# A change to a kernel

A Trainium2 kernel in raw Bass. Each change is traced through the code before it is run; then its result is given, and at the end why.

## The inputs

From the reference program:

~~~python
kernel_name = 'mk_flamingo_gated_d2_seqx_r8_7550d1'
~~~

The reference program's inputs, by name, type and shape:

~~~text
x: float32 [32, 100, 256]
ctx_512: float32 [32, 1444, 64]
g_xattn: float32 [2]
g_ffn: float32 [2]
L0_xattn_Wq: float32 [256, 256]
L0_xattn_Wkv_expand: float32 [512, 64]
L0_xattn_Wout: float32 [256, 256]
L0_ffn_router_w: float32 [8, 256]
L0_ffn_w_gate: float32 [8, 176, 256]
L0_ffn_w_up: float32 [8, 176, 256]
L0_ffn_w_down: float32 [8, 256, 176]
L1_xattn_Wq: float32 [2048, 256]
L1_xattn_w_kc_q: float32 [16, 128, 192]
L1_xattn_w_kc_kv: float32 [16, 128, 64]
L1_xattn_W_qr: float32 [16, 192, 64]
L1_xattn_W_kr: float32 [16, 64, 64]
L1_xattn_Wo: float32 [256, 2048]
L1_ffn_w1: float32 [1024, 256]
L1_ffn_b1: float32 [1024]
L1_ffn_gamma: float32 [1024]
L1_ffn_beta: float32 [1024]
L1_ffn_w2: float32 [256, 1024]
L1_ffn_b2: float32 [256]
~~~

## The kernel

This version passes the check below. Parts that the changes do not touch are left out, as marked.

~~~python
from contextlib import ExitStack
import concourse.bass as bass
from concourse import mybir
F32 = mybir.dt.float32
F32R = mybir.dt.float32r
BF16 = mybir.dt.bfloat16
U32 = mybir.dt.uint32
ALU = mybir.AluOpType
ACT = mybir.ActivationFunctionType
AX = mybir.AxisListType
B, S, D = 32, 100, 256
LK, DL = 1444, 64
G = 4
NG = B // G
T = G * S
KT = D // 128
H = 16
HD = D // H
E, I = 8, 176
# ... lines 20 to 22 left out
HALF = CQ // 2
NT = 12
KP = 121
CH = 2
CQS = H * S // CH
QT = [128] * 6 + [32]
F = 1024
EPS = 1e-5
PRIMED = 1
ROUND = 12582912.0
def keys_of(r):
    return KP if r < 4 else KP - 1
# ... lines 35 to 65 left out
        sb = lambda n, s, d=F32: ctx.enter_context(nc.sbuf_tensor(n, s, d))
        ps = lambda n, s, d=F32: ctx.enter_context(nc.psum_tensor(n, s, d))
        def count(name):
            counters.append(sem(name))
            return counters[-1]
# ... lines 71 to 95 left out
        s_ps = ps("a_s_ps", [128, 4, 512])
        p_ps = ps("a_p_ps", [128, 2, 512])
        o_ps = ps("a_o_ps", [128, 512])
# ... lines 99 to 104 left out
        s_ready, max_ready, diff_ready = count("a_s_ready"), count("a_max_ready"), count("a_diff_ready")
        prob_ready, pt_ready, pt_copied, pv_done = count("a_prob_ready"), count("a_pt_ready"), count("a_pt_copied"), count("a_pv_done")
        rden_ready, cn_ready, ct_ready, ct_copied = count("a_rden_ready"), count("a_cn_ready"), count("a_ct_ready"), count("a_ct_copied")
        f_ready, x_added = count("a_f_ready"), count("a_x_added")
# ... lines 109 to 212 left out
                    def add_x(b):
                        v.wait_ge(f_ready, PRIMED + it * G + b + 1)
                        v.scalar_tensor_tensor(xg(b), f_ps[0:S, 0:D], m.tg[0:S, 0:1], xg(b), ALU.mult, ALU.add).then_inc(x_added, 1)
# ... lines 216 to 391 left out
def phase_moe(nc, outer, sem, io, m):
    counters = []
    with ExitStack() as ctx:
        sb = lambda n, s, d=F32: ctx.enter_context(nc.sbuf_tensor(n, s, d))
        ps = lambda n, s, d=F32: ctx.enter_context(nc.psum_tensor(n, s, d))
        def count(name):
            counters.append(sem(name))
            return counters[-1]
# ... lines 400 to 432 left out
        x_added = count("b_x_added")
# ... lines 434 to 436 left out
        with nc.Block() as block:
# ... lines 438 to 603 left out
            def _(pe):
                parts = ((0, 0), (0, 1), (1, 0))
                def turn_rows(it):
                    pe.wait_ge(xn_ready, PRIMED + (it + 1) * G)
                    for k in range(KT):
                        for j in range(G):
                            mm = pe.transpose(gu_ps[:, 1, k, j * S:(j + 1) * S], xn[:, j, k * 128:(k + 1) * 128], m.ident[0:S, 0:S])
                        mm.then_inc(xt_ps_ready, 1)
# ... lines 612 to 674 left out
def phase_l1_weights(nc, outer, sem, io, m):
    with ExitStack() as ctx:
        sb = lambda n, s, d=F32: ctx.enter_context(nc.sbuf_tensor(n, s, d))
        ps = lambda n, s, d=F32: ctx.enter_context(nc.psum_tensor(n, s, d))
# ... lines 679 to 686 left out
        with nc.Block() as block:
# ... lines 688 to 728 left out
            def _(a):
                for h in range(H):
                    a.wait_ge(m_mm, h + 1)
                    src = b_ps[0:HALF, h % 2, 0:2 * DL].rearrange("p (i d) -> p i d", i=2)
                    a.activation(m.mqk[:, :, h, :], src, ACT.Copy).then_inc(m_out, 1)
                for hh in range(H // 2):
                    a.wait_ge(c_mm, hh + 1)
                    a.activation(m.cvo[:, hh, :], b_ps[:, 2 + hh % 2, 0:D], ACT.Copy).then_inc(c_out, 1)
# ... lines 737 to 743 stand in the diff
    with ExitStack() as ctx:
        counters = []
        sb = lambda n, s, d=F32: ctx.enter_context(nc.sbuf_tensor(n, s, d))
        ps = lambda n, s, d=F32: ctx.enter_context(nc.psum_tensor(n, s, d))
        def count(name):
            counters.append(sem(name))
            return counters[-1]
        qcos, qsin = sb("c_qcos", [HALF, 2, S]), sb("c_qsin", [HALF, 2, S])
        kcos, ksin = sb("c_kcos", [KP, NT, DL]), sb("c_ksin", [KP, NT, DL])
# ... lines 753 to 755 left out
        rc, rs, rot = sb("c_rc", [HALF, 2, T]), sb("c_rs", [HALF, 2, T]), sb("c_rot", [HALF, 4, 2, T])
        q1 = sb("c_q1", [128, G, CH * CQS], F32R)
        q2 = sb("c_q2", [65, G, CH * CQS], F32R)
        kv, kva = sb("c_kv", [KP, NT, DL]), sb("c_kva", [KP, NT, DL])
        val, ones = sb("c_val", [KP, 2, NT, DL]), sb("c_ones", [KP, 32])
# ... lines 761 to 774 stand in the diff
        xt_ps_ready, split_hi, xt_ready = count("c_xt_ps_ready"), count("c_split_hi"), count("c_xt_ready")
        wide_ready, roped, rot_ready = count("c_wide_ready"), count("c_roped"), count("c_rot_ready")
        q_ps_ready, q1_ready, q2_ready = count("c_q_ps_ready"), count("c_q1_ready"), count("c_q2_ready")
        kv_loaded, kv_roped, kva_ready = sem("c_kv_loaded"), count("c_kv_roped"), count("c_kva_ready")
        v_ready = count("c_v_ready")
# ... lines 780 to 818 stand in the diff
        with nc.Block() as block:
            @block.sync
            def _(sp):
                for c in counters:
                    sp.sem_inc(c, PRIMED)
# ... lines 824 to 827 left out
                def load_keys(b):
                    src = io["ctx_512"][bass.ds(b, 1)].rearrange("b l d -> (b l) d")
                    main = src[0:NT * 120].rearrange("(p r) d -> p r d", r=NT)
                    sp.dma_start(kv[0:120], main).then_inc(kv_loaded, 16)
# ... lines 832 to 838 stand in the diff
                    sp.dma_start(io["den"].rearrange("(p f) -> p f", p=S), rden[:]).then_inc(rdb_row, 16)
                    sp.wait_ge(rdb_row, 16 * (ch + 1))
# ... lines 841 to 850 stand in the diff
                    sp.sem_inc(m.carrier, 1)
                    sp.dma_start(io["spill"][bass.ds(b, 1)].rearrange("b s d -> (b s) d"), xr[:, j, :]).then_inc(x_stored, 16)
                    sp.wait_ge(x_stored, 16 * (b + 1))
                    sp.sem_inc(m.carrier, 1)
                    if more:
                        load_residual(b + G, j)
                def head(gi, prev):
# ... lines 858 to 883 stand in the diff
                sp.dma_start(kcos[:], io["kcos"]).then_inc(t_loaded, 16)
                sp.dma_start(ksin[:], io["ksin"]).then_inc(t_loaded, 16)
                load_keys(0)
# ... lines 887 to 890 left out
                load_keys(1)
                head(0, False)
                with sp.Fori(0, NG - 1) as it:
                    group(it, True)
                    head(it + 1, True)
                group(NG - 1, False)
                spread_denominators(B * CH - 1)
                store_rows(B - 1, G - 1, False)
                sp.wait_ge(row_loaded, B * CH * NQT * 16)
                sp.wait_ge(kv_loaded, B * 48)
                sp.wait_ge(t_loaded, 16 * 4)
                sp.wait_ge(xa_loaded, 16 * NG)
                for j in range(G):
                    sp.wait_ge(xr_loaded[j], 16 * NG)
                sp.sem_inc(m.carrier, 1)
                sp.wait_ge(x_stored, 16 * B)
                sp.sem_inc(m.carrier, 1)
            @block.gpsimd
            def _(g):
# ... lines 910 to 930 stand in the diff
                    g.wait_ge(k1_hi, PRIMED + (b + 1) * 3)
                    g.sem_inc(m.carrier, 1)
                    g.tensor_copy(k2[j % 2][0:DL, :], k1[j % 2][0:DL, :]).then_inc(k2_ready, 1)
                def head(gi):
                    for i in range(H):
                        n = gi * H + i
                        if i >= 4:
                            g.wait_ge(q_ps_ready, PRIMED + gi * (H // 2) + i // 2 - 1)
                        for a in range(2):
                            g.wait_ge(roped, PRIMED + 4 * n + 2 * (a + 1))
# ... lines 941 to 960 stand in the diff
                    group(it, True)
                    head(it + 1)
                group(NG - 1, False)
            @block.vector
            def _(v):
# ... lines 966 to 979 left out
                def split_keys(b, j):
                    for k in range(3):
                        cols = slice(k * 4 * KP, (k + 1) * 4 * KP)
                        v.wait_ge(k1_hi, PRIMED + b * 3 + k + 1)
                        v.tensor_tensor(k1[j % 2][DL:128, cols], m_ps[0:DL, k, 0:4 * KP], k1[j % 2][0:DL, cols].bitcast(F32),
                                        ALU.subtract).then_inc(k1_ready, 1)
                def reduce_max(ch, c, t):
                    n = QT[t]
                    v.wait_ge(maxs_ready, PRIMED + ch * NQT + t + 1)
                    v.tensor_reduce(mneg[0:n, c, t:t + 1], m_ps[0:n, :, 0:4 * KP], AX.XY, ALU.max, negate=True).then_inc(mneg_ready, 1)
                def invert(ch):
                    v.wait_ge(den_loaded, 64 * (ch + 1))
                    v.reciprocal(rden[:], den[:]).then_inc(rden_ready, 1)
                def normalise(ch, c):
                    v.wait_ge(rdb_loaded, 32 * (ch + 1))
                    v.tensor_tensor(ct[:, c, :], onum[:], rdb[:], ALU.mult).then_inc(ct_ready, 1)
                def add_x(b, j, n):
# ... lines 997 to 1010 stand in the diff
                        for a in range(2):
                            if i >= 1:
                                v.wait_ge(rot_ready, PRIMED + 2 * n - 1 + a)
                            for dst, tab, half in ((rc, qcos, a), (rs, qsin, 1 - a)):
                                v.tensor_tensor(dst[:, a, :].rearrange("p (b s) -> p b s", b=G),
                                                wide_bank(i, half)[0:HALF, 0:T].rearrange("p (b s) -> p b s", b=G),
# ... lines 1017 to 1054 stand in the diff
                    v.memset(k2[i][DL:DL + 1, :].bitcast(F32), 1.0).then_inc(consts, 1)
                v.memset(ones[:], 1.0).then_inc(consts, 1)
# ... lines 1057 to 1060 left out
                head(0, False)
                with v.Fori(0, NG - 1) as it:
# ... lines 1063 to 1068 stand in the diff
                v.wait_ge(x_added, PRIMED + B)
            @block.scalar
            def _(a):
                def copy_queries(gi, pair):
                    a.wait_ge(q_ps_ready, PRIMED + gi * (H // 2) + pair + 1)
                    a.sem_inc(m.carrier, 1)
# ... lines 1075 to 1081 stand in the diff
                        a.activation(k1[j % 2][0:DL, k * 4 * KP:(k + 1) * 4 * KP], m_ps[0:DL, k, 0:4 * KP], ACT.Copy).then_inc(k1_hi, 1)
                def drain(ch):
# ... lines 1084 to 1120 stand in the diff
                    pe.wait_ge(xn_ready, PRIMED + (n + 1) * G)
                    for k in range(KT):
                        for j in range(G):
                            mm = pe.transpose(m_ps[:, k, j * S:(j + 1) * S], xa[:, j, k * 128:(k + 1) * 128], m.ident[0:S, 0:S])
                        mm.then_inc(xt_ps_ready, 1)
                def turn_keys(b, j):
                    pe.wait_ge(kva_ready, PRIMED + (b + 1) * 2)
                    pe.sem_inc(m.carrier, 1)
                    for k in range(3):
                        for r in range(4 * k, 4 * k + 4):
                            mm = pe.transpose(m_ps[0:DL, k, (r - 4 * k) * KP:(r - 4 * k + 1) * KP], kva[:, r, :], m.ident[0:KP, 0:KP])
# ... lines 1132 to 1147 stand in the diff
                        mm = pe.matmul(m_ps[0:S, 2, 0:D], ct[:, hh // 4, (hh % 4) * S:(hh % 4 + 1) * S], m.cvo[:, hh, :], start=(hh == 0), stop=(hh == H // 2 - 1))
                    mm.then_inc(f_ready, 1)
                def head(gi, prev):
# ... lines 1151 to 1158 stand in the diff
                                    mm = pe.matmul(wide_bank(i, a)[0:HALF, 0:T], m.a[w][:, k, HEADS[i], a * HALF:(a + 1) * HALF], xt[x][:, k, :],
                                                   start=(q == 0 and k == 0), stop=(q == 2 and k == KT - 1))
                        mm.then_inc(wide_ready, 1)
                    def absorbed(pair):
                        n = gi * (H // 2) + pair
                        pe.wait_ge(rot_ready, PRIMED + 4 * (n + 1))
                        if pair >= 1:
# ... lines 1166 to 1251 stand in the diff
                with pe.Fori(0, NG - 1) as it:
# ... lines 1253 to 1258 stand in the diff
    P = 128
    NTL = B * S // P
    CK = 5
# ... lines 1262 to 1264 left out
    with ExitStack() as ctx:
        counters = []
        sb = lambda n, s, d=F32: ctx.enter_context(nc.sbuf_tensor(n, s, d))
        ps = lambda n, s, d=F32: ctx.enter_context(nc.psum_tensor(n, s, d))
        def count(name):
            counters.append(sem(name))
            return counters[-1]
        rows = sb("d_rows", [P, NTL, D])
# ... lines 1273 to 1275 left out
        ones = sb("d_ones", [128, 128])
# ... lines 1277 to 1308 left out
        y_ready, x_added, stored, res_ready = count("d_y_ready"), count("d_x_added"), sem("d_stored"), count("d_res_ready")
# ... lines 1310 to 1312 left out
        with nc.Block() as block:
# ... lines 1314 to 1366 left out
            def _(v):
# ... lines 1368 to 1372 left out
                def rows_ahead(c):
                    tiles = slice(c * CK, (c + 1) * CK)
# ... lines 1375 to 1518 left out
            def _(pe):
                def turn_rows(c):
                    pe.wait_ge(vec, PRIMED + (c + 1) * NX)
                    for k in range(KT):
                        if c * KT + k > 0:
                            pe.wait_ge(xt_ready, PRIMED + c * KT + k)
                        for j in range(CK):
                            mm = pe.transpose(t_ps[:, 0, j * P:(j + 1) * P], xq[:, j, k * 128:(k + 1) * 128], identb[:])
                        mm.then_inc(xt_ps_ready, 1)
# ... lines 1528 to 1564 left out
def build(nc, io):
    with ExitStack() as outer:
        sb = lambda n, s, d=F32: outer.enter_context(nc.sbuf_tensor(n, s, d))
        sem = lambda n: outer.enter_context(nc.semaphore(n))
# ... lines 1569 to 1572 left out
        m.carrier = sem("wait_carrier")
        io["spill"] = nc.dram_tensor("x_spill", (B, S, D), F32, kind="Internal").ap()
        io["den"] = nc.dram_tensor("l1_denominators", (CQS,), F32, kind="Internal").ap()
# ... lines 1576 to 1607 left out
    rows = np.zeros((40, E * I), np.float32)
    for e in range(E):
        rows[e] = rows[32 + e] = row_expert == e
# ... lines 1611 to 1623 left out
def kernel(**inputs):
# ... lines 1625 to 1647 left out
    for n, v in lay.items():
        arrays[f"in_{n}"] = v
        io[n] = nc.dram_tensor(f"in_{n}", v.shape, F32, kind="ExternalInput").ap()
    io["out"] = nc.dram_tensor("out_rows", (B, S, D), F32, kind="ExternalOutput").ap()
# ... lines 1652 to 1654 left out
~~~

## The check

Each version is built for the chip and then run in the instruction-level simulator with its race detector on. The run must end, and the outputs must be finite and agree with the reference within bounds. A version can fail by a data race, a semaphore race, a deadlock, NaN or inf, wrong values, a read of memory that it has not written, or a refusal by the build. The simulator fills memory that was never written with NaN and refuses most reads of bytes that still belong to an earlier tile.

## Change 1, to the kernel above

~~~diff
--- before.py
+++ after.py
@@ -737,7 +737,8 @@
 def phase_l1_attention(nc, outer, sem, io, m):
     NQT = len(QT)
     NU = G * CH * NT
-    LAG = 2
+    NP, CP, BP = NU // 2, NT // 2, CH * NT // 2
+    ACC = CP - 1
     CT = CH * NT
     HEADS = [2 * i for i in range(H // 2)] + [2 * i + 1 for i in range(H // 2)]
     HALFQ, QUART = CQS // 2, CQS // 4
@@ -761,14 +762,13 @@
         k1 = [sb(f"c_k1{i}", [128, NT * KP], F32R) for i in range(2)]
         k2 = [sb(f"c_k2{i}", [65, NT * KP], F32R) for i in range(2)]
         mneg = sb("c_mneg", [128, 2, NQT], F32R)
-        p = sb("c_p", [KP, 3, CQS])
+        p, psum, acc = sb("c_p", [KP, 4, CQS]), sb("c_psum", [KP, 2, CQS]), sb("c_acc", [KP, CQS])
         onum, oden, rdb, ct = sb("c_onum", [128, HALFQ]), sb("c_oden", [128, QUART]), sb("c_rdb", [128, HALFQ]), sb("c_ct", [128, 2, HALFQ])
         den, rden = sb("c_den", [S, CQS // S]), sb("c_rden", [S, CQS // S])
-        s_ps = ps("c_s_ps", [128, 3, 512])
+        s_ps = ps("c_s_ps", [128, 4, 512])
         o_ps = ps("c_o_ps", [128, 512])
-        d_ps = ps("c_d_ps", [128, 512])
         m_ps = ps("c_m_ps", [128, 3, 512])
-        wide_bank = lambda i, a: (s_ps[:, 2 * (i % 2) + a, :] if (i % 2, a) != (1, 1) else o_ps[:, :])
+        wide_bank = lambda i, a: s_ps[:, 2 * (i % 2) + a, :]
         t_loaded, consts = sem("c_t_loaded"), count("c_consts")
         xa_loaded, xr_loaded, x_stored = sem("c_xa_loaded"), [sem(f"c_xr_loaded{j}") for j in range(G)], sem("c_x_stored")
         ln, rstd_ready, xn_ready = count("c_ln"), count("c_rstd_ready"), count("c_xn_ready")
@@ -780,39 +780,42 @@
         kt_ready, k1_hi, k1_ready, k2_ready = count("c_kt_ready"), count("c_k1_hi"), count("c_k1_ready"), count("c_k2_ready")
         maxs_ready, mneg_ready, row_loaded = count("c_maxs_ready"), count("c_mneg_ready"), sem("c_row_loaded")
         s_ready, exp_ready = count("c_s_ready"), count("c_exp_ready")
+        psum_ready, acc_ready, den_done, od_ready = count("c_psum_ready"), count("c_acc_ready"), count("c_den_done"), count("c_od_ready")
         pv_done, on_ready, rden_ready, ct_ready = count("c_pv_done"), count("c_on_ready"), count("c_rden_ready"), count("c_ct_ready")
         den_loaded, rdb_row, rdb_loaded = sem("c_den_loaded"), sem("c_rdb_row"), sem("c_rdb_loaded")
         f_ready, x_added = count("c_f_ready"), count("c_x_added")
         parts = ((0, 0), (0, 1), (1, 0))
-        HEAD_MAX, HEAD_PROJECT = (4, 6, 7, 9, 10, 11, 12), 5
+        HEAD_DEN, HEAD_KEYS, HEAD_PROJECT, HEAD_MAX = 1, 2, 6, (4, 7, 8, 10, 11, 12, 13)
         MAX_FIRST = len([i for i in HEAD_MAX if i < HEAD_PROJECT])
         def beside_head(i):
-            todo = []
-            if i == 1:
-                todo.append(("keys", 0))
+            if i == HEAD_DEN:
+                return ("den", -1)
+            if i == HEAD_KEYS:
+                return ("keys", 0)
             if i == HEAD_PROJECT:
-                todo.append(("project", -1))
+                return ("project", -1)
             if i in HEAD_MAX:
-                todo.append(("max", 0, 0, HEAD_MAX.index(i)))
-            return todo
-        LATER, NEXT = (0, 1, 2, 4, 5, 6, 7), (13, 14, 16, 17, 18, 20, 21)
-        def beside_tile(j, c, r):
-            at, todo = c * NT + r, []
-            if at in LATER:
-                todo.append(("max", j, 1, LATER.index(at)))
-            if at == 9 and j > 0:
-                todo.append(("project", j - 1))
-            if j + 1 < G:
-                if at == 11:
-                    todo.append(("keys", j + 1))
-                if at in NEXT:
-                    todo.append(("max", j + 1, 0, NEXT.index(at)))
-            elif at == 17:
-                todo.append(("rows",))
-            return todo
-        def tiles():
-            for u in range(NU):
-                yield u, u // CT, u // NT % CH, u % NT
+                return ("max", 0, 0, HEAD_MAX.index(i))
+            return ("none",)
+        FIRST, LATER, NEXT = (1, 2, 3, 4, 5, 6, 7), (0, 1, 3, 4, 5, 6, 7), (10, 11, 13, 15, 17, 19, 20)
+        def beside(j, slot):
+            later = LATER if j > 0 else FIRST
+            if slot in later:
+                return ("max", j, 1, later.index(slot))
+            if slot == 2 or slot == 14:
+                return ("den", (j * CH + slot // 14) - 1)
+            if slot == 9 and j > 0:
+                return ("project", j - 1)
+            if slot == 8 and j + 1 < G:
+                return ("keys", j + 1)
+            if slot in NEXT and j + 1 < G:
+                return ("max", j + 1, 0, NEXT.index(slot))
+            if slot == 17:
+                return ("rows",)
+            return ("none",)
+        def pairs():
+            for u in range(NP):
+                yield u, u // BP, u // CP % CH, u % CP
         def head_cols(i):
             h = HEADS[i]
             return slice((h % 2) * CQS + (h // 2) * S, (h % 2) * CQS + (h // 2 + 1) * S)
@@ -832,7 +835,7 @@
                     sp.dma_start(kv[120:121, 0:4, :], src[1440:1444].unsqueeze(0)).then_inc(kv_loaded, 16)
                     sp.dma_start(kv[120:121, 4:NT, :], src[1432:1440].unsqueeze(0)).then_inc(kv_loaded, 16)
                 def spread_denominators(ch):
-                    sp.wait_ge(on_ready, PRIMED + (ch + 1) * 2)
+                    sp.wait_ge(od_ready, PRIMED + ch + 1)
                     for i in range(4):
                         sp.dma_start(den[i * S // 4:(i + 1) * S // 4, :], oden[32 * i:32 * i + 1, :].rearrange("o (p f) -> o p f", p=S // 4)).then_inc(den_loaded, 16)
                     sp.wait_ge(rden_ready, PRIMED + ch + 1)
@@ -841,10 +844,10 @@
                     sp.wait_ge(ct_ready, PRIMED + ch)
                     for i in range(2):
                         sp.dma_start(rdb[i * DL:(i + 1) * DL, :], io["den"][i * HALFQ:(i + 1) * HALFQ].partition_broadcast(DL)).then_inc(rdb_loaded, 16)
-                def load_row(ch, j, c):
-                    sp.wait_ge(mneg_ready, PRIMED + (ch + 1) * NQT)
-                    sp.sem_inc(m.carrier, 1)
-                    for t in range(NQT):
+                def load_row(ch, j, c, t0, t1):
+                    for t in range(t0, t1):
+                        sp.wait_ge(mneg_ready, PRIMED + ch * NQT + t + 1)
+                        sp.sem_inc(m.carrier, 1)
                         sp.dma_start(q2[DL:DL + 1, j, c * CQS + t * 128:c * CQS + t * 128 + QT[t]].bitcast(F32), mneg[0:QT[t], c, t:t + 1].bitcast(F32)).then_inc(row_loaded, 16)
                 def store_rows(b, j, more):
                     sp.wait_ge(x_added, PRIMED + b + 1)
@@ -858,26 +861,29 @@
                     if prev:
                         spread_denominators(gi * G * CH - 1)
                         store_rows(gi * G - 1, G - 1, True)
-                    load_row(gi * G * CH, 0, 0)
+                    load_row(gi * G * CH, 0, 0, 0, NQT)
                 def group(it, more):
                     for j in range(G):
                         b = it * G + j
+                        load_row(b * CH + 1, j, 1, 0, 2)
                         if j > 0:
                             spread_denominators(b * CH - 1)
-                        load_row(b * CH + 1, j, 1)
+                        load_row(b * CH + 1, j, 1, 2, NQT)
+                        if more or j + 2 < G:
+                            sp.wait_ge(kva_ready, PRIMED + (b + 2) * 2)
+                            sp.sem_inc(m.carrier, 1)
+                            load_keys(b + 2)
                         if j > 0:
                             store_rows(b - 1, j - 1, more)
                         if j == 0 and more:
                             sp.wait_ge(xt_ps_ready, PRIMED + (it + 1) * KT)
                             sp.sem_inc(m.carrier, 1)
                             load_rows(it + 1)
+                        if j + 1 < G:
+                            load_row((b + 1) * CH, j + 1, 0, 0, 3)
                         spread_denominators(b * CH)
                         if j + 1 < G:
-                            load_row((b + 1) * CH, j + 1, 0)
-                        if more or j + 2 < G:
-                            sp.wait_ge(kva_ready, PRIMED + (b + 2) * 2)
-                            sp.sem_inc(m.carrier, 1)
-                            load_keys(b + 2)
+                            load_row((b + 1) * CH, j + 1, 0, 3, NQT)
                 load_rows(0)
                 sp.dma_start(qcos[:], io["qcos"]).then_inc(t_loaded, 16)
                 sp.dma_start(qsin[:], io["qsin"]).then_inc(t_loaded, 16)
@@ -910,21 +916,24 @@
                 def deviation(n):
                     g.wait_ge(ln, PRIMED + (n + 1) * (2 * G + 1))
                     g.tensor_tensor(rstd[:], ve[:], m.mhalf[0:S, 0:G], ALU.pow).then_inc(rstd_ready, 1)
-                def rotate_keys(b):
-                    if not isinstance(b, int):
-                        g.wait_ge(kt_ready, PRIMED + b * 3)
-                    g.wait_ge(kv_loaded, (b + 1) * 48)
-                    g.wait_ge(v_ready, PRIMED + b)
-                    g.tensor_tensor(kva[:], kv[:], kcos[:], ALU.mult).then_inc(kv_roped, 1)
-                    g.wait_ge(kv_roped, PRIMED + 2 * b + 1)
-                    g.tensor_tensor(kv[:], kv[:], ksin[:], ALU.mult).then_inc(kv_roped, 1)
-                    g.wait_ge(kv_roped, PRIMED + 2 * b + 2)
-                    for a in range(2):
-                        c0 = slice(a * DL // 2, (a + 1) * DL // 2)
-                        c1 = slice((1 - a) * DL // 2, (2 - a) * DL // 2)
-                        g.tensor_tensor(kva[:, :, c0], kva[:, :, c0], kv[:, :, c1], ALU.add).then_inc(kva_ready, 1)
+                def rotate_keys(b, a):
+                    if a == 0:
+                        if not isinstance(b, int):
+                            g.wait_ge(kt_ready, PRIMED + b * 3)
+                        g.wait_ge(kv_loaded, (b + 1) * 48)
+                        g.wait_ge(v_ready, PRIMED + b)
+                        g.tensor_tensor(kva[:], kv[:], kcos[:], ALU.mult).then_inc(kv_roped, 1)
+                    if a == 1:
+                        g.wait_ge(kv_roped, PRIMED + 2 * b + 1)
+                        g.tensor_tensor(kv[:], kv[:], ksin[:], ALU.mult).then_inc(kv_roped, 1)
+                    if a == 2:
+                        g.wait_ge(kv_roped, PRIMED + 2 * b + 2)
+                        for i in range(2):
+                            c0 = slice(i * DL // 2, (i + 1) * DL // 2)
+                            c1 = slice((1 - i) * DL // 2, (2 - i) * DL // 2)
+                            g.tensor_tensor(kva[:, :, c0], kva[:, :, c0], kv[:, :, c1], ALU.add).then_inc(kva_ready, 1)
+                def place_values(b, i):
                     g.wait_ge(kva_ready, PRIMED + 2 * b + 2)
-                def place_values(b, i):
                     g.sem_inc(m.carrier, 1)
                     g.tensor_copy(val[:, i, :, :], kva[:]).then_inc(v_ready, 1)
                 def copy_keys(b, j):
@@ -941,20 +950,30 @@
                             g.tensor_tensor(rot[:, i % 4, a, :], rc[:, a, :], rs[:, a, :], ALU.add).then_inc(rot_ready, 1)
                         if i == 5:
                             copy_keys(gi * G, 0)
+                def add_pair(it, u, j, c, q):
+                    k = keys_of(2 * q)
+                    g.wait_ge(exp_ready, PRIMED + 4 * (it * NP + u + 1))
+                    g.wait_ge(acc_ready, PRIMED + ACC * ((it * G + j) * CH + c) + max(q - 2, 1) * (q > 1))
+                    g.sem_inc(m.carrier, 1)
+                    g.tensor_tensor(psum[0:k, u % 2, :], p[0:k, 2 * u % 4, :], p[0:k, (2 * u + 1) % 4, :], ALU.add).then_inc(psum_ready, 1)
                 def group(it, more):
-                    for j in range(G):
-                        b = it * G + j
+                    for u, j, c, q in pairs():
+                        b, at = it * G + j, c * CP + q
+                        add_pair(it, u, j, c, q)
                         if more or j + 1 < G:
-                            rotate_keys(b + 1)
-                            g.wait_ge(pv_done, PRIMED + b * CT)
-                            place_values(b + 1, (j + 1) % 2)
-                        if j + 1 < G:
+                            if at < 3:
+                                rotate_keys(b + 1, at)
+                            if at == 4:
+                                g.wait_ge(pv_done, PRIMED + b * CT)
+                                place_values(b + 1, (j + 1) % 2)
+                        if at == 5 and j + 1 < G:
                             copy_keys(b + 1, j + 1)
-                        elif more:
+                        if at == 5 and j + 1 == G and more:
                             deviation(it + 1)
                 deviation(0)
                 g.wait_ge(t_loaded, 16 * 4)
-                rotate_keys(0)
+                for i in range(3):
+                    rotate_keys(0, i)
                 place_values(0, 0)
                 head(0)
                 with g.Fori(0, NG - 1) as it:
@@ -997,14 +1016,25 @@
                     v.wait_ge(f_ready, PRIMED + b + 1)
                     v.wait_ge(xr_loaded[j], 16 * (n + 1))
                     v.scalar_tensor_tensor(xr[:, j, :], m_ps[0:S, 2, 0:D], m.tg[0:S, 1:2], xr[:, j, :], ALU.mult, ALU.add).then_inc(x_added, 1)
+                def add_sums(ch, q, n):
+                    k = keys_of(2 * q)
+                    v.wait_ge(psum_ready, PRIMED + n + 1)
+                    if q == 1:
+                        v.wait_ge(den_done, PRIMED + ch)
+                        v.tensor_tensor(acc[0:k, :], psum[0:k, 0, :], psum[0:k, 1, :], ALU.add).then_inc(acc_ready, 1)
+                    if q > 1:
+                        v.wait_ge(acc_ready, PRIMED + ACC * ch + q - 1)
+                        v.tensor_tensor(acc[0:k, :], acc[0:k, :], psum[0:k, q % 2, :], ALU.add).then_inc(acc_ready, 1)
                 def head(gi, prev):
                     def low_queries(pair):
                         v.wait_ge(q1_ready, PRIMED + 4 * (gi * (H // 2) + pair + 1))
                         v.sem_inc(m.carrier, 1)
                         for half in range(2):
                             rows = slice(half * DL, (half + 1) * DL)
-                            v.tensor_tensor(q2[0:DL, :, head_cols(2 * pair + half)], d_ps[rows, 0:T].rearrange("p (b s) -> p b s", b=G),
+                            v.tensor_tensor(q2[0:DL, :, head_cols(2 * pair + half)], o_ps[rows, 0:T].rearrange("p (b s) -> p b s", b=G),
                                             q1[rows, :, head_cols(2 * pair + half)].bitcast(F32), ALU.subtract).then_inc(q2_ready, 1)
+                    if prev:
+                        add_sums(gi * G * CH - 1, CP - 1, gi * NP - 1)
                     for i in range(H):
                         n = gi * H + i
                         v.wait_ge(wide_ready, PRIMED + n + 1)
@@ -1017,38 +1047,40 @@
                                                 tab[:, half, :].unsqueeze(1).broadcast_to((HALF, G, S)), ALU.mult).then_inc(roped, 1)
                         if i >= 3 and i % 2 == 1:
                             low_queries(i // 2 - 1)
-                        if prev and i == 1:
+                        if prev and i == 3:
                             invert(gi * G * CH - 1)
-                        if prev and i == 4:
+                        if prev and i == 5:
                             normalise(gi * G * CH - 1, 1)
-                        for what, *at in beside_head(i):
-                            if what == "keys":
-                                split_keys(gi * G, 0)
-                            if what == "project" and prev:
-                                add_x(gi * G - 1, G - 1, gi - 1)
-                            if what == "max":
-                                reduce_max(gi * G * CH, 0, at[2])
+                        what, *at = beside_head(i)
+                        if what == "keys":
+                            split_keys(gi * G, 0)
+                        if what == "project" and prev:
+                            add_x(gi * G - 1, G - 1, gi - 1)
+                        if what == "max":
+                            reduce_max(gi * G * CH, 0, at[2])
                     low_queries(H // 2 - 1)
                 def group(it, more):
-                    for u, j, c, r in tiles():
-                        n = it * NU + u
+                    for u, j, c, q in pairs():
                         ch = (it * G + j) * CH + c
-                        if (j, c) != (0, 0) and r == 3:
-                            invert(ch - 1)
-                        if (j, c) != (0, 0) and r == 6:
+                        if (j, c) != (0, 0) and q == 4:
                             normalise(ch - 1, 1 - c)
-                        for what, *at in beside_tile(j, c, r):
+                        for half in range(2):
+                            what, *at = beside(j, (u % BP) * 2 + half)
                             if what == "keys":
                                 split_keys(it * G + at[0], at[0])
                             if what == "max":
                                 reduce_max((it * G + at[0]) * CH + at[1], at[1], at[2])
                             if what == "project":
                                 add_x(it * G + at[0], at[0], it)
-                            if what == "rows" and more:
+                            if what == "rows" and j == G - 1 and more:
                                 split_rows(it + 1)
-                        if more and (j, c, r) == (G - 1, 0, 8):
+                            if half == 0 and u > 0:
+                                add_sums(ch if q > 0 else ch - 1, (q - 1) % CP, it * NP + u - 1)
+                        if (j, c) != (0, 0) and q == 2:
+                            invert(ch - 1)
+                        if more and (j, c, q) == (G - 1, 0, 4):
                             row_stats(it + 1)
-                        if more and (j, c, r) == (G - 1, 1, 0):
+                        if more and (j, c, q) == (G - 1, 1, 0):
                             normalise_rows(it + 1)
                 row_stats(0)
                 for i in range(2):
@@ -1063,6 +1095,7 @@
                     group(it, True)
                     head(it + 1, True)
                 group(NG - 1, False)
+                add_sums(B * CH - 1, CP - 1, NG * NP - 1)
                 invert(B * CH - 1)
                 normalise(B * CH - 1, 1)
                 add_x(B - 1, G - 1, NG - 1)
@@ -1075,7 +1108,7 @@
                     for i in range(2):
                         for half in range(2):
                             a.activation(q1[half * DL:(half + 1) * DL, :, head_cols(2 * pair + i)],
-                                         d_ps[i * DL:(i + 1) * DL, 0:T].rearrange("p (b s) -> p b s", b=G), ACT.Copy).then_inc(q1_ready, 1)
+                                         o_ps[i * DL:(i + 1) * DL, 0:T].rearrange("p (b s) -> p b s", b=G), ACT.Copy).then_inc(q1_ready, 1)
                 def copy_keys(b, j):
                     for k in range(3):
                         a.wait_ge(kt_ready, PRIMED + b * 3 + k + 1)
@@ -1084,37 +1117,50 @@
                     a.wait_ge(pv_done, PRIMED + (ch + 1) * NT)
                     a.wait_ge(ct_ready, PRIMED + ch)
                     a.activation(onum[:], o_ps[:, 0:HALFQ], ACT.Copy).then_inc(on_ready, 1)
-                    a.activation(oden[:], d_ps[:, 0:QUART], ACT.Copy).then_inc(on_ready, 1)
-                def head(gi):
+                def drain_sums(ch):
+                    a.wait_ge(den_done, PRIMED + ch + 1)
+                    a.wait_ge(den_loaded, 64 * ch)
+                    a.sem_inc(m.carrier, 1)
+                    a.activation(oden[:], m_ps[:, 0, 0:QUART], ACT.Copy).then_inc(od_ready, 1)
+                def head(gi, prev):
                     for i in range(H):
                         if i >= 3 and i % 2 == 1:
                             copy_queries(gi, i // 2 - 1)
-                        for what, *at in beside_head(i):
-                            if what == "keys":
-                                copy_keys(gi * G, 0)
+                        what, *at = beside_head(i)
+                        if what == "den" and prev:
+                            drain_sums(gi * G * CH - 1)
+                        if what == "keys":
+                            copy_keys(gi * G, 0)
                     copy_queries(gi, H // 2 - 1)
                 def group(it):
-                    for u, j, c, r in tiles():
-                        n = it * NU + u
-                        ch, k = (it * G + j) * CH + c, keys_of(r)
-                        for i in range(2):
-                            a.wait_ge(s_ready, PRIMED + 2 * n + i + 1)
-                            if u >= 3:
-                                a.wait_ge(pv_done, PRIMED + n - 2)
-                            else:
-                                a.wait_ge(pv_done, PRIMED + it * NU)
-                            a.activation(p[0:k, u % 3, i * CQS // 2:(i + 1) * CQS // 2], s_ps[0:k, (2 * u + i) % 3, 0:CQS // 2], ACT.Exp).then_inc(exp_ready, 1)
-                        if (j, c) != (0, 0) and r == LAG - 1:
+                    for u, j, c, q in pairs():
+                        ch, k = (it * G + j) * CH + c, keys_of(2 * q)
+                        for w in range(2 * u, 2 * u + 2):
+                            n = it * NU + w
+                            for i in range(2):
+                                a.wait_ge(s_ready, PRIMED + 2 * n + i + 1)
+                                if w >= 4:
+                                    a.wait_ge(pv_done, PRIMED + n - 3)
+                                    a.wait_ge(psum_ready, PRIMED + it * NP + u - 1)
+                                else:
+                                    a.wait_ge(pv_done, PRIMED + it * NU)
+                                    a.wait_ge(psum_ready, PRIMED + it * NP)
+                                a.activation(p[0:k, w % 4, i * HALFQ:(i + 1) * HALFQ], s_ps[0:k, (2 * w + i) % 4, 0:HALFQ], ACT.Exp).then_inc(exp_ready, 1)
+                        if (j, c) != (0, 0) and q == 0:
                             drain(ch - 1)
-                        for what, *at in beside_tile(j, c, r):
+                        for half in range(2):
+                            what, *at = beside(j, (u % BP) * 2 + half)
+                            if what == "den" and at[0] >= 0:
+                                drain_sums(it * G * CH + at[0])
                             if what == "keys":
                                 copy_keys(it * G + at[0], at[0])
                     drain((it * G + G) * CH - 1)
-                head(0)
+                head(0, False)
                 with a.Fori(0, NG - 1) as it:
                     group(it)
-                    head(it + 1)
+                    head(it + 1, True)
                 group(NG - 1)
+                drain_sums(B * CH - 1)
             @block.tensor
             def _(pe):
                 def turn_rows(n):
@@ -1132,16 +1178,16 @@
                         mm.then_inc(kt_ready, 1)
                 def maxima(b, j, c, t):
                     ch, n = b * CH + c, QT[t]
-                    if t > 0:
-                        pe.wait_ge(mneg_ready, PRIMED + ch * NQT + t)
-                    elif c == 0:
-                        pe.wait_ge(k1_ready, PRIMED + (b + 1) * 3)
-                    else:
-                        pe.wait_ge(mneg_ready, PRIMED + ch * NQT)
+                    pe.wait_ge(mneg_ready, PRIMED + ch * NQT + t)
                     for k in range(3):
                         mm = pe.matmul(m_ps[0:n, k, 0:4 * KP], q1[:, j, c * CQS + t * 128:c * CQS + t * 128 + n],
                                        k1[j % 2][:, k * 4 * KP:(k + 1) * 4 * KP], start=True, stop=True)
                     mm.then_inc(maxs_ready, 1)
+                def sums(ch):
+                    pe.wait_ge(acc_ready, PRIMED + ACC * (ch + 1))
+                    for q in range(4):
+                        mm = pe.matmul(m_ps[q * 32:(q + 1) * 32, 0, 0:QUART], ones[:], acc[:, q * QUART:(q + 1) * QUART], start=True, stop=True)
+                    mm.then_inc(den_done, 1)
                 def project(b):
                     pe.wait_ge(ct_ready, PRIMED + (b + 1) * CH)
                     for hh in range(H // 2):
@@ -1151,8 +1197,6 @@
                     def wide(i):
                         if i >= 2:
                             pe.wait_ge(roped, PRIMED + 4 * (gi * H + i - 1))
-                        elif i == 1 and prev:
-                            pe.wait_ge(on_ready, PRIMED + gi * G * CH * 2)
                         for a in range(2):
                             for q, (w, x) in enumerate(parts):
                                 for k in range(KT):
@@ -1166,86 +1210,112 @@
                             pe.wait_ge(q1_ready, PRIMED + 4 * n)
                             pe.wait_ge(q2_ready, PRIMED + 2 * n)
                         elif prev:
-                            pe.wait_ge(on_ready, PRIMED + gi * G * CH * 2)
+                            pe.wait_ge(on_ready, PRIMED + gi * G * CH)
                         for a in range(2):
                             for half in range(2):
                                 i = 2 * pair + half
-                                mm = pe.matmul(d_ps[half * DL:(half + 1) * DL, 0:T], m.mqk[:, a, HEADS[i], :], rot[:, i % 4, a, :], start=(a == 0), stop=(a == 1))
+                                mm = pe.matmul(o_ps[half * DL:(half + 1) * DL, 0:T], m.mqk[:, a, HEADS[i], :], rot[:, i % 4, a, :], start=(a == 0), stop=(a == 1))
                         mm.then_inc(q_ps_ready, 1)
                     pe.wait_ge(xt_ready, PRIMED + (gi + 1) * KT)
                     for i in range(H):
                         wide(i)
                         if i >= 3 and i % 2 == 1:
                             absorbed(i // 2 - 1)
-                        for what, *at in beside_head(i):
-                            if what == "keys":
-                                turn_keys(gi * G, 0)
-                            if what == "project" and prev:
-                                pe.wait_ge(mneg_ready, PRIMED + gi * G * CH * NQT + MAX_FIRST)
-                                project(gi * G - 1)
-                            if what == "max":
-                                needed = min((128 * at[2] + 127) // S, H // 2 - 1)
-                                pe.wait_ge(q1_ready, PRIMED + 4 * (gi * (H // 2) + needed // 2 + 1))
-                                if at[2] == MAX_FIRST and prev:
-                                    pe.wait_ge(x_added, PRIMED + gi * G)
-                                maxima(gi * G, 0, 0, at[2])
+                        what, *at = beside_head(i)
+                        if what == "den" and prev:
+                            sums(gi * G * CH - 1)
+                        if what == "keys":
+                            if prev:
+                                pe.wait_ge(od_ready, PRIMED + gi * G * CH)
+                            turn_keys(gi * G, 0)
+                        if what == "project" and prev:
+                            pe.wait_ge(k1_ready, PRIMED + (gi * G + 1) * 3)
+                            pe.wait_ge(mneg_ready, PRIMED + gi * G * CH * NQT + MAX_FIRST)
+                            project(gi * G - 1)
+                        if what == "max":
+                            needed = min((128 * at[2] + 127) // S, H // 2 - 1)
+                            pe.wait_ge(q1_ready, PRIMED + 4 * (gi * (H // 2) + needed // 2 + 1))
+                            if at[2] == 0:
+                                pe.wait_ge(k1_ready, PRIMED + (gi * G + 1) * 3)
+                            if at[2] == MAX_FIRST and prev:
+                                pe.wait_ge(x_added, PRIMED + gi * G)
+                            maxima(gi * G, 0, 0, at[2])
                     absorbed(H // 2 - 1)
-                    pe.wait_ge(q1_ready, PRIMED + 2 * (gi + 1) * H)
-                    pe.wait_ge(q2_ready, PRIMED + (gi + 1) * H)
                 def group(it, more):
-                    def scores(u, j, c, r):
+                    def scores(w, j, c, r):
                         k = keys_of(r)
                         if r == 0:
                             pe.wait_ge(row_loaded, 16 * NQT * ((it * G + j) * CH + c + 1))
                             pe.sem_inc(m.carrier, 1)
                             pe.wait_ge(k2_ready, PRIMED + it * G + j + 1)
+                            if j == 0:
+                                pe.wait_ge(q1_ready, PRIMED + 2 * it * H + H * (c + 1))
+                                pe.wait_ge(q2_ready, PRIMED + it * H + H // 2 * (c + 1))
                         for i in range(2):
-                            at = 2 * u + i
-                            if at >= 3:
-                                pe.wait_ge(exp_ready, PRIMED + 2 * it * NU + at - 2)
-                            cols = slice(c * CQS + i * CQS // 2, c * CQS + (i + 1) * CQS // 2)
-                            o = s_ps[0:k, at % 3, 0:CQS // 2]
+                            at = 2 * w + i
+                            if at >= 4:
+                                pe.wait_ge(exp_ready, PRIMED + 2 * it * NU + at - 3)
+                            cols = slice(c * CQS + i * HALFQ, c * CQS + (i + 1) * HALFQ)
+                            o = s_ps[0:k, at % 4, 0:HALFQ]
                             pe.matmul(o, k1[j % 2][:, r * KP:r * KP + k], q1[:, j, cols], start=True, stop=False)
                             mm = pe.matmul(o, k2[j % 2][:, r * KP:r * KP + k], q2[:, j, cols], start=False, stop=True)
                             mm.then_inc(s_ready, 1)
-                    def values(u, j, c, r):
-                        n, k = it * NU + u, keys_of(r)
+                    def values(w, j, c, r):
+                        n, k = it * NU + w, keys_of(r)
                         pe.wait_ge(exp_ready, PRIMED + 2 * n + 2)
                         if r == 0 and c == 0:
                             pe.wait_ge(v_ready, PRIMED + it * G + j + 1)
+                        if r == 0 and (j, c) == (0, 0):
+                            pe.wait_ge(q2_ready, PRIMED + (it + 1) * H)
                         if r == 0 and (j, c) != (0, 0):
-                            pe.wait_ge(on_ready, PRIMED + ((it * G + j) * CH + c) * 2)
+                            pe.wait_ge(on_ready, PRIMED + (it * G + j) * CH + c)
                         for i in range(2):
-                            pe.matmul(o_ps[i * DL:(i + 1) * DL, 0:HALFQ], val[0:k, j % 2, r, :], p[0:k, u % 3, i * HALFQ:(i + 1) * HALFQ],
-                                      start=(r == 0), stop=(r == NT - 1))
-                        for q in range(4):
-                            mm = pe.matmul(d_ps[q * 32:(q + 1) * 32, 0:QUART], ones[0:k, :], p[0:k, u % 3, q * QUART:(q + 1) * QUART],
+                            mm = pe.matmul(o_ps[i * DL:(i + 1) * DL, 0:HALFQ], val[0:k, j % 2, r, :], p[0:k, w % 4, i * HALFQ:(i + 1) * HALFQ],
                                            start=(r == 0), stop=(r == NT - 1))
                         mm.then_inc(pv_done, 1)
-                    def beside(j, c, r):
-                        for what, *at in beside_tile(j, c, r):
-                            if what == "keys":
-                                pe.wait_ge(mneg_ready, PRIMED + ((it * G + j) * CH + 2) * NQT)
+                    def job(j, slot):
+                        b = it * G + j
+                        what, *at = beside(j, slot)
+                        if what == "den" and at[0] >= 0:
+                            if slot == 2:
+                                pe.wait_ge(mneg_ready, PRIMED + (b * CH + 1) * NQT + LATER.index(1) + 1)
+                            elif j + 1 < G:
+                                pe.wait_ge(mneg_ready, PRIMED + (b + 1) * CH * NQT + NEXT.index(13) + 1)
+                            else:
+                                pe.wait_ge(x_added, PRIMED + b)
+                            sums(it * G * CH + at[0])
+                        if what == "keys":
+                            pe.wait_ge(mneg_ready, PRIMED + (b * CH + 2) * NQT)
+                            turn_keys(it * G + at[0], at[0])
+                        if what == "project":
+                            if j + 1 < G:
+                                pe.wait_ge(k1_ready, PRIMED + (b + 2) * 3)
+                            else:
+                                pe.wait_ge(mneg_ready, PRIMED + (b * CH + 2) * NQT)
+                            project(it * G + at[0])
+                        if what == "max":
+                            if at[1:] == [0, 0]:
+                                pe.wait_ge(k1_ready, PRIMED + (b + 2) * 3)
                                 if j > 0:
-                                    pe.wait_ge(x_added, PRIMED + it * G + j)
-                                turn_keys(it * G + at[0], at[0])
-                            if what == "max":
-                                maxima(it * G + at[0], *at)
-                            if what == "project":
-                                pe.wait_ge(mneg_ready, PRIMED + ((it * G + j) * CH + 2) * NQT)
-                                project(it * G + at[0])
-                            if what == "rows" and more:
-                                pe.wait_ge(x_added, PRIMED + it * G + j)
-                                turn_rows(it + 1)
-                    late = []
-                    for u, j, c, r in tiles():
-                        scores(u, j, c, r)
-                        if len(late) == LAG:
-                            values(*late.pop(0))
-                        late.append((u, j, c, r))
-                        beside(j, c, r)
-                    for at in late:
-                        values(*at)
+                                    pe.wait_ge(x_added, PRIMED + b)
+                            if at[1:] == [1, 0] and j == 0:
+                                pe.wait_ge(q1_ready, PRIMED + 2 * (it + 1) * H)
+                            if (slot == 3 and j > 0) or slot == 15:
+                                pe.wait_ge(od_ready, PRIMED + b * CH + slot // 15)
+                            maxima(it * G + at[0], *at)
+                        if what == "rows" and j == G - 1 and more:
+                            pe.wait_ge(od_ready, PRIMED + b * CH + 1)
+                            turn_rows(it + 1)
+                    for u, j, c, q in pairs():
+                        for w in (2 * u, 2 * u + 1):
+                            scores(w, j, c, w % NT)
+                        job(j, (u % BP) * 2)
+                        if u > 0:
+                            for w in (2 * u - 2, 2 * u - 1):
+                                values(w, w // CT, w // NT % CH, w % NT)
+                        job(j, (u % BP) * 2 + 1)
+                    for w in (NU - 2, NU - 1):
+                        values(w, G - 1, CH - 1, w % NT)
                 pe.wait_ge(consts, PRIMED + 3)
                 turn_rows(0)
                 head(0, False)
@@ -1253,6 +1323,9 @@
                     group(it, True)
                     head(it + 1, True)
                 group(NG - 1, False)
+                pe.wait_ge(x_added, PRIMED + B - 1)
+                sums(B * CH - 1)
+                pe.wait_ge(od_ready, PRIMED + B * CH)
                 project(B - 1)
 def phase_l1_ffn(nc, outer, sem, io, m):
     FT = F // 128
~~~

### Trace

1. The hunks in order.
- Constants: `LAG` goes; NP=48, CP=6, BP=12, ACC=5.
- Buffers: `p` gets 4 slots; `psum` (2 slots) and `acc` are new; `s_ps` has 4 banks; `d_ps` goes; `wide_bank` uses `s_ps` only. PSUM: 4+1+3 = 8 banks.
- Semaphores: `psum_ready`, `acc_ready`, `den_done`, `od_ready` are new.
- Schedule: `beside_head` and `beside(j, slot)`; FIRST/LATER/NEXT slots; NEXT moves from 13.. to 10...
- Sync: `spread_denominators` waits `od_ready`; `load_row` is split by t; `group` is reordered.
- GpSimd: `rotate_keys` in three parts, `add_pair`.
- Vector: `add_sums`, moved `invert`/`normalise`; queries read from `o_ps`.
- Scalar: `drain_sums`, `on_ready` now one per chunk, exps over 4 slots.
- Tensor: `sums`, `job`, new waits, `values` without denominators; a tail.

2. Are the rows of `psum` and `acc` written before they are read? `keys_of(2 * q)` is 121 for q=0,1 and 120 after. q=1 writes `acc[0:121]` from two 121-row slots, so `sums` over all of `acc` reads written rows. Odd r has the same k as its even partner. Closed.

3. Can `add_pair` overwrite a `psum` slot still being read? CP is even, so u%2 = q%2. It waits for `ACC*ch + max(q-2,1)*(q>1)`: q=0 and 1 need all five adds of the previous chunk; q=2 and 3 need add 1, which read both slots; q=4 needs add 2 (slot 0); q=5 needs add 3 (slot 1). Each is the last reader. `add_sums` waits for `psum_ready` n+1 and, for q>1, its predecessor's `acc_ready`; at q=1 `den_done` ≥ ch releases `acc`. Closed.

4. Slots of `p`: w≥4 waits `pv_done` n-3, so values n-4 is done, and `psum_ready` u-1, so pair u-2 is added. For w<4 both wait for the whole previous group. `s_ps` bank at%4 waits for `exp_ready` at-3, the exp of at-4. At the start of a group `scores` waits only for half of the queries (`H * (c + 1)`); are the wide products in `s_ps` all read? `absorbed(7)` on the same queue waited for `rot_ready` through the last head, and that comes after all `roped`. Closed.

5. `o_ps` in the head: the first `absorbed` waits for `on_ready` gi*8, the drain of the last chunk. The first `values` of a group waits for `q2_ready` (it+1)*16, the last reader of query products. Later chunks wait `on_ready` = chunk number. Closed.

6. `m_ps` by slot, b with j=1. Slots 0,1: max t=0,1. Slot 2: `sums` waits mneg 14b+9, t=0,1 reduced. Slot 3 waits `od_ready` 2b, which `drain_sums(2b-1)` gives. Slot 8: `turn_keys` waits for all seven. Slot 9: `project` waits k1 3(b+2). Slot 10 waits k1 and `x_added` b. Slot 14: `sums` waits for t=0..2 of the next (slots 10, 11, 13). Slot 15 waits `od_ready` 2b+1. For j=3, slot 14 waits `x_added` b and slot 17 `od_ready`. Each bank reuse has its wait. In the head: den at 1, keys after `od_ready`, project at 6 after k1 and the first maximum, max again after `x_added`. Closed.

7. Is there a cycle? `sums` at slot 2 needs the last add of ch-1, which Vector does in pair 0, half 0. `drain_sums` follows on Scalar in pair 1, `invert` on Vector after pair 2, `normalise` at pair 4, `project` at slot 9. Sync issues rows t=0,1 before the spread and t=2..6 after it, before the scores of pair 6. GpSimd blocks in `copy_keys` at 5 for slot 8's keys, which do not need its later sums. No cycle appears.

8. `row_loaded` is one counter for every row DMA. The reader is `pe.wait_ge(row_loaded, 16 * NQT * (... + 1))` at r=0 only. Do increments of a later chunk arrive before that wait passes? For c=1 rows: maxima of c=1 stand at slots 0.. (FIRST from 1), after `scores` of pair 0, which waited for c=0's rows. Ordered.

9. The same for the next key block's c=0 rows. These use NEXT = (10, 11, 13, ...). Slots 10 and 11 are `job`s of pair 5; the c=1 `scores` wait is at pair 6, later on the Tensor queue. So maxima t=0,1 of chunk 2b+2 are issued before the wait for chunk 2b+1 (value 112*(2b+2)). In the old table NEXT began at 13, after the scores of tile 12.

10. Does Sync hold those DMAs back? After `load_row(b * CH + 1, j, 1, 2, NQT)` come `kva_ready`, `load_keys`, `store_rows` (its wait is on `x_stored`), for j=0 `load_rows`, and then `load_row((b + 1) * CH, j + 1, 0, 0, 3)`. That waits only for `mneg_ready` 7*(2b+2)+t+1, which slots 10 and 11 supply for t=0,1. None of these waits on `row_loaded`; Sync's only such wait is in the tail.

11. Numbers, b=0: the wait is for 224. Chunk 0 gives 112 and has been waited for; chunk 1's seven DMAs give 112 more. Chunk 2's t=0 and t=1 may add 32 before Tensor reaches or passes the wait. So 224 can be met with two of chunk 1's rows still in flight. The Trainium skill says completion is not FIFO per issuing engine, and that two DMAs in flight sharing a semaphore can let a wait pass before the earlier has landed. The `q2` row of c=1 would then be read against an unordered DMA write.

12. Could anything else prove chunk 1's rows landed? `mneg_ready` proves the source was written, not the destination. `x_stored` covers other DMAs, and here their landing does not prove that these rows landed. For j=3 there is no next row load in the group, but j=0..2 are exposed on each trip. t=2 at slot 13 is behind the wait and is ordered.

13. Remaining places: `oden` waits `den_loaded` 64*ch before rewriting; `onum` waits `ct_ready` ch; the tail projects after `od_ready`. GpSimd touches SBUF only. `sums` writes 400 fp32 columns, 1600 bytes, inside one bank. These close.

14. Weighing: the new sums and bank reuse hold. The fault is the row counter: the wait before c=1 scores can be met by the next block's row DMAs, with nothing ordering them. Values in an ordinary run would probably still come right, since chunk 1's rows are issued long before; the forecast is that the race detector reports the semaphore, and the possible `q2` data race ranks behind it.

Verdict before the run: it fails with a semaphore race (chance of passing: 30 in 100).

### Result

The version failed with a semaphore race.

~~~text
SemaphoreRace: PE (I-10546) waits for semaphore $196 c_row_loaded >= 224, which can be met by SP (I-3351) (incremented it to 128), SP (I-3356) (incremented it to 144), SP (I-3361) (incremented it to 160), SP (I-3366) (incremented it to 176), SP (I-3371) (incremented it to 192), SP (I-3376) (incremented it to 208), SP (I-3381) (incremented it to 224) and also by SP (I-3356) (incremented it to 144), SP (I-3361) (incremented it to 160), SP (I-3366) (incremented it to 176), SP (I-3371) (incremented it to 192), SP (I-3376) (incremented it to 208), SP (I-3381) (incremented it to 224), SP (I-3430) (incremented it to 240): on hardware the wait may pass after either.
~~~

## Trying a fix

Steps 9 to 11 found it. The 224 on `c_row_loaded` is chunk 1's total for b=0; I-3351 to I-3381 are its seven rows, and I-3430 (240) is chunk 2's first, which can replace I-3351. Sync must see 224 before issuing chunk 2's rows.

~~~diff
--- before.py
+++ after.py
@@ -881,4 +881,5 @@
                             load_rows(it + 1)
                         if j + 1 < G:
+                            sp.wait_ge(row_loaded, 16 * NQT * (b * CH + 2))
                             load_row((b + 1) * CH, j + 1, 0, 0, 3)
                         spread_denominators(b * CH)
~~~

Every row DMA of the next block now comes after all increments that the c=1 `scores` wait counts, for j=0 to 2 on each trip. Rows of c=1 already follow the c=0 wait through the maxima. The new wait needs only DMAs that Sync has already issued, so it adds no cycle, and it counts exactly 112 per chunk. The remaining risk is a second race in the new PSUM sharing that this message hid. Chance of passing: 82 in 100.

The patched version passed the check.

The run confirms that ordering chunk 2's rows behind 224 closes the race and that no second fault shows in the simulator; the patched version was not run on a chip. The patch cures the fault. "Sync must see 224" is too strong: a wait on `s_ready` for tile 12 would also order those rows after Tensor's wait. Given up is having chunk 2's first row DMAs in flight beside chunk 1's.

## Why change 1 failed

The deciding rule is in the message and in the Trainium skill's page on DMA: DMAs in flight on one semaphore can meet a wait before the earlier one has landed. Before the change, `NEXT` began at 13, `load_row` waited for all seven maxima, and `spread_denominators(b * CH)` stood ahead of the load. On a chip the scores could read stale `q2` row bytes; not run there.

The trace in hindsight. The forecast was right. Steps 9 to 11 decided it. The message confirms the exchange with one early DMA; the second one in step 11 follows from the code.

Step 10 is false in "`store_rows` (its wait is on `x_stored`)": it first waits for `x_added`, PRIMED + b for block b-1, which follows slot 9's project, so its conclusion stands.

Step 13 is false in "400 fp32 columns, 1600 bytes": CQS is 800, so `QUART` is 200 columns, 800 bytes.

Step 3 is inexact in "Each is the last reader" for q=0: the last reader of slot 0 in the previous chunk is its fourth add, and the wait asks for the fifth too, so its conclusion stands.

Step 10 printed the early load and its wait per t but missed that the change had removed two other protections: the spread ahead of the load and the wait for all seven maxima. The `q2` data race ranked second has the same cause, and the patched version lacks it.

To carry over. When a change issues the next chunk's DMAs earlier on a semaphore shared with the present chunk, check whether any of them is ordered neither after the present chunk's wait nor after all the increments that this wait counts; either order is enough.
